# A change to a kernel

A Trainium2 kernel in raw Bass. Each change is traced through the code before it is run; then its result is given, and at the end why.

## The inputs

From the reference program:

~~~python
kernel_name = 'mk_decoder_postln_d2_seqx_r4_f53d2a'
~~~

The reference program's inputs, by name, type and shape:

~~~text
x: float32 [16, 128, 512]
ctx_2048: float32 [16, 128, 512]
pos_BxS2: int32 [16, 128]
itok_BxS_4096_4607: int32 [16, 128]
mask_BxS2_bk0: bool [16, 128]
L0_attn_A_log: float32 [512, 16]
L0_attn_x_proj_w: float32 [32, 512]
L0_attn_x_proj_b: float32 [32]
L0_attn_dt_proj_w: float32 [512, 512]
L0_attn_dt_proj_b: float32 [512]
L0_attn_out_proj_w: float32 [512, 512]
L0_attn_out_proj_b: float32 [512]
L0_xattn_Wq: float32 [2048, 512]
L0_xattn_Wk: float32 [512, 512]
L0_xattn_Wv: float32 [512, 512]
L0_xattn_Wo: float32 [512, 2048]
L0_xattn_q_norm_w: float32 [128]
L0_xattn_k_norm_w: float32 [128]
L0_ffn_W_g: float32 [2048, 512]
L0_ffn_W_u: float32 [2048, 512]
L0_ffn_W_d: float32 [512, 2048]
L1_attn_Wq: float32 [512, 512]
L1_attn_Wk: float32 [128, 512]
L1_attn_Wv: float32 [128, 512]
L1_attn_Wo: float32 [512, 512]
L1_xattn_norm_w: float32 [512]
L1_xattn_wq: float32 [512, 512]
L1_xattn_wk: float32 [512, 512]
L1_xattn_wv: float32 [512, 512]
L1_xattn_wo: float32 [512, 512]
L1_xattn_wg: float32 [512, 512]
L1_ffn_gate_w: float32 [64, 512]
L1_ffn_mask_up_w: float32 [8, 512, 8]
L1_ffn_gate_proj_w: float32 [8, 352, 512]
L1_ffn_up_proj_w: float32 [8, 352, 512]
L1_ffn_down_proj_w: float32 [8, 512, 352]
L1_ffn_inv_map: int32 [8, 8]
~~~

## The kernel

This version passes the check below. Parts that the changes do not touch are left out, as marked.

~~~python
import concourse.bass as bass
from concourse import mybir
from contextlib import ExitStack
F32 = mybir.dt.float32
BF16 = mybir.dt.bfloat16
I32 = mybir.dt.int32
U8 = mybir.dt.uint8
ALU = mybir.AluOpType
ACT = mybir.ActivationFunctionType
AX = mybir.AxisListType
P = 128
SEQS = 16
D = 512
KB = D // P
ROUND = 12582912.0
class Frame:
# ... lines 17 to 23 stand in the diff
        kept = [stack.enter_context(nc.semaphore(name, n)) for name, n in zip(names, free[lasting - 8:lasting])]
        self.ahead_loaded, self.xattn_first, self.ffn_signed = kept[:3]
# ... lines 26 to 32 left out
    def sb(self, name, shape, dt, stack=None):
        return (stack or self.stack).enter_context(self.nc.sbuf_tensor(name, shape, dt))
# ... lines 35 to 45 left out
class Count:
    def __init__(self, frame, name, per=1):
        self.sem, self.per = frame.sem(name), per
    def at(self, s, n=None):
        return s * self.per + (self.per if n is None else n)
class WeightLoader:
    def __init__(self, fr, st, tag, width=2048, buffers=2, stage=None, early=0, early_loaded=None):
        self.fr = fr
        self.early, self.early_loaded = early, early_loaded
        self.WIDTH, self.N = width, buffers
        self.stage = stage or [fr.sb(f"{tag}_wstage{j}", [P, self.WIDTH], F32, st)[:, :] for j in range(buffers)]
# ... lines 57 to 59 left out
    def add(self, dram, high, low, func=ACT.Copy):
        n = dram.shape[1]
        for a in range(0, n, self.WIDTH):
            b = min(n, a + self.WIDTH)
            self.chunks.append((dram[:, a:b], high[:, a:b], None if low is None else low[:, a:b], func))
    def sync(self, sp, low_done, first=0, last=None):
        for c, (src, _, low, _) in list(enumerate(self.chunks))[first:last]:
# ... lines 67 to 72 left out
    def scalar(self, act, first=0, last=None):
        for c, (src, high, _, func) in list(enumerate(self.chunks))[first:last]:
# ... lines 75 to 79 left out
    def vector(self, eng, low_done, first=0, last=None):
        if first:
            eng.wait_ge(low_done, first)
        for c, (src, high, low, _) in list(enumerate(self.chunks))[first:last]:
# ... lines 84 to 104 left out
    def __init__(self, fr, st, tag, eps=1e-5, r=None):
        self.fr, self.eps = fr, eps
# ... lines 107 to 143 left out
    def __init__(self, fr, st, tag, eps=1e-5):
        self.fr, self.eps = fr, eps
# ... lines 146 to 177 left out
    def __init__(self, fr, st, tag, least=None):
        self.fr, self.least = fr, least
# ... lines 180 to 203 left out
        self.fr = fr
        up, down = w_g.shape[1], w_d.shape[1]
# ... lines 206 to 219 left out
def stage_ffn(fr, w_g, w_u, w_d, *next_weights):
    nc = fr.nc
    H = w_g.shape[1] // KB
    HB = H // P
    TQ, QS = 4, SEQS // 4
    TW = QS * P
    CW = SignLoader.WIDTH
    with ExitStack() as st:
# ... lines 228 to 243 left out
        prod = [fr.sb(f"f_prod{j}", [P, TW], F32, st) for j in range(2)]
        pTh = [fr.sb(f"f_pTh{j}", [P, HB, TW], BF16, st) for j in range(2)]
        pTl = [fr.sb(f"f_pTl{j}", [P, HB, TW], BF16, st) for j in range(2)]
        ps_g = [fr.ps(f"f_psg{j}", [P, TW], F32, st) for j in range(2)]
        ps_u = [fr.ps(f"f_psu{j}", [P, TW], F32, st) for j in range(2)]
# ... lines 249 to 273 left out
        prod_done = Count(fr, "f_prodd", HB)
        high = Count(fr, "f_high", HB)
# ... lines 276 to 485 left out
        def _(pe):
# ... lines 487 to 498 left out
            def up(q, b):
                n = HB * q + b
                if b == 0:
                    pe.wait_ge(qT_ready.sem, qT_ready.at(QS * q + QS - 1))
                if q == 0 and b % per_chunk == 0:
                    pe.wait_ge(signed, 2 * (b // per_chunk) + 2)
                if n >= 2:
                    pe.wait_ge(scaled.sem, n - 1)
                for k in range(KB):
                    mm = pe.matmul(ps_g[b % 2][:, :], sg[:, b, k, :], qT[q % 2][:, k, :], start=k == 0, stop=k == KB - 1)
                mm.then_inc(g_done.sem, 1)
                if n >= 2:
                    pe.wait_ge(prod_done.sem, n - 1)
                for k in range(KB):
                    mm = pe.matmul(ps_u[b % 2][:, :], su[:, b, k, :], qT[q % 2][:, k, :], start=k == 0, stop=k == KB - 1)
                mm.then_inc(u_done.sem, 1)
# ... lines 515 to 527 left out
            def up_rows(b, s):
                if s == 0:
                    pe.wait_ge(signed, 2)
                cols = slice(s * P, (s + 1) * P)
# ... lines 532 to 561 left out
def stage_moe(fr, w_router, w_sections, inv_map, expert_id, part_mask, out, scale_dram):
    nc = fr.nc
    G, E = 8, 64
    GE = E // G
    IB = 3
    I = IB * P
    R = 2 * 4 * GE
    M = 2 * R
    S = len(SECTIONS)
    WCOLS = 2 * KB * I + IB * D + KB * M
    T = SEQS * P
    TQ = 4
    TW = T // TQ
    NB = [sec[0] for sec in SECTIONS]
    FIRST = [TQ * sum(NB[:c]) for c in range(S)]
    BLOCKS = [(c, q, b) for c in range(S) for q in range(TQ) for b in range(NB[c])]
    RING = 4
# ... lines 579 to 588 stand in the diff
        pmask = fr.sb("m_pmask", [M, 4], F32, st)
# ... lines 590 to 617 stand in the diff
            return buf[:, n:n + size].rearrange("p (k n) -> p k n", k=IB if kind == "down" else KB)
        stored = fr.sem("m_stored")
# ... lines 620 to 635 left out
        w_low = Count(fr, "m_wlow", 4)
# ... lines 637 to 639 left out
        scale_loaded = [fr.sem(f"m_scaleloaded{j}") for j in range(RING)]
        soft_turned = Count(fr, "m_softturned", 2)
        softT_ready = Count(fr, "m_softTready", 4)
        moved = Count(fr, "m_moved", 2)
        move_high = Count(fr, "m_movehigh", 2)
        move_low = Count(fr, "m_movelow", 2)
        move_mid = Count(fr, "m_movemid", 2)
        move_ready = Count(fr, "m_moveready", 2)
        up_done = Count(fr, "m_up")
        gated_done = Count(fr, "m_gatedd")
        raw_done = Count(fr, "m_rawd")
        prod_done = Count(fr, "m_prodd")
        a_high = Count(fr, "m_ahigh")
        a_low = Count(fr, "m_alow")
# ... lines 654 to 659 stand in the diff
        RT_SOFT = RT_B + 7
        PIECES = ((0, KB * I), (KB * I, 2 * KB * I), (2 * KB * I, WCOLS))
# ... lines 662 to 676 left out
        def rows(h):
            return slice(h * R, (h + 1) * R)
        def number(c, q, b):
# ... lines 680 to 685 stand in the diff
                if a < z:
                    yield a - b * P, z - b * P, group
        scale_count = []
        for n, (c, q, b) in enumerate(BLOCKS):
            before = scale_count[n - RING] if n >= RING else 0
# ... lines 691 to 693 left out
        def _(sp):
            sp.dma_start(router[:, :, :].rearrange("p k e -> p (k e)"), w_router).then_inc(router_in, 16)
            sp.dma_start(invi[:, :], inv_map).then_inc(small, 16)
            sp.dma_start(eid[:, :], expert_id).then_inc(small, 16)
            sp.dma_start(pmask[:, :], part_mask).then_inc(small, 16)
            def next_weights(c):
# ... lines 700 to 705 stand in the diff
            for q in range(TQ):
                sp.wait_ge(scale_copied, q + 1)
                sp.dma_start(scale_dram[:, q * TW:(q + 1) * TW], scale[q][0:G, :]).then_inc(scale_stored, 16)
            sp.wait_ge(scale_stored, 16 * TQ)
# ... lines 710 to 718 stand in the diff
            for q in range(TQ - 1):
# ... lines 720 to 726 left out
        def _(pool):
            def x_low(s):
                wait_float(pool, s)
                pool.wait_ge(xTh_ready.sem, xTh_ready.at(s))
                pool.tensor_tensor(xTl[:, :, s * P:(s + 1) * P], xTf[s % 4][:, :, :], xTh[:, :, s * P:(s + 1) * P],
                                   ALU.subtract).then_inc(xTl_pool.sem, 1)
            def w_low_part(c, j, piece):
                lo, hi = PIECES[piece]
                pool.wait_ge(w_high.sem, w_high.at(c, piece + 1))
                pool.tensor_tensor(wlo[j][:, lo:hi], stage[:, lo:hi], wh[j][:, lo:hi], ALU.subtract).then_inc(w_low.sem, 1)
                if piece == 2:
                    def last(buf):
# ... lines 739 to 748 stand in the diff
                                           ALU.subtract).then_inc(a_low.sem, 1)
                        piece = n - number(c, 1, 0)
                        if 0 <= piece < 3 and c + 1 < S:
                            w_low_part(c + 1, 1 - j, piece)
                    if q and c == S - 1:
                        ln.gpsimd(pool, q - 1)
            for s in range(SEQS):
                if not dve_low(s):
# ... lines 757 to 759 left out
            for c in range(S):
# ... lines 761 to 764 left out
        def _(act):
            def x_float(s):
# ... lines 767 to 770 left out
                act.activation(xTf[s % 4][:, :, :].rearrange("p k t -> p (k t)"), bank[s % 4][:, :], ACT.Copy).then_inc(float_act.sem, 1)
# ... lines 772 to 775 left out
            def w_high_part(c, j, piece):
# ... lines 777 to 780 left out
                act.activation(wh[j][:, lo:hi], stage[:, lo:hi], ACT.Copy).then_inc(w_high.sem, 1)
            def exponentials(h, part):
                half = slice(8 * h, 8 * h + 8)
                act.wait_ge(rt[h], (RT_A, RT_B)[part])
                act.activation((score, rep)[part][:, half, :], logits[:, half, :], ACT.Exp).then_inc(rt_exp[h], 1)
            def weights_turned(h):
                for q in (2 * h, 2 * h + 1):
                    act.wait_ge(we_turned, q + 1)
                    act.activation(weT[:, q * 512:(q + 1) * 512], bank[WET_BANKS[q]][0:E, :], ACT.Copy).then_inc(weT_ready, 1)
            def scales(h):
                for q in (2 * h, 2 * h + 1):
                    act.wait_ge(scale_done, q + 1)
                    act.activation(scale[q][0:G, :], bank[WET_BANKS[q]][0:G, :], ACT.Copy).then_inc(scale_copied, 1)
            def soft_half(c, j, h):
# ... lines 795 to 814 stand in the diff
                            for h in range(2):
                                soft_half(c + 1, 1 - j, h)
# ... lines 817 to 824 stand in the diff
                x_high(s)
# ... lines 826 to 841 left out
        def _(dve):
# ... lines 843 to 854 left out
            def step(h, ins):
# ... lines 856 to 889 left out
            def best(h):
# ... lines 891 to 896 left out
                half = slice(8 * h, 8 * h + 8)
# ... lines 898 to 901 left out
            def soft_shifted(h):
                half, cols = slice(8 * h, 8 * h + 8), slice(8 * h * G, 8 * (h + 1) * G)
# ... lines 904 to 913 left out
            def soft_parts(h):
                cols = slice(8 * h * G, 8 * (h + 1) * G)
# ... lines 916 to 924 left out
                for k in (0, 2, 3):
                    step(h, dve.tensor_copy(parts[:, :, k, :], exps))
                wait(h)
                step(h, dve.tensor_tensor(parts[:, :, 1, :], exps, parts[:, :, 0, :], ALU.subtract))
                assert n[h] == RT_SOFT, n
            def mover_rows(c, j):
# ... lines 931 to 937 stand in the diff
                        ins = dve.tensor_scalar(move_l[rows(h), lo:hi], move_l[rows(h), lo:hi], pmask[rows(h), k + 1:k + 2], None, ALU.mult)
                    ins.then_inc(move_mid.sem, 1)
                    dve.wait_ge(move_mid.sem, move_mid.at(c, h + 1))
                    for lo, hi, group in SECTIONS[c][1]:
                        k = 2 * (group - SECTIONS[c][2])
# ... lines 943 to 948 stand in the diff
                if dve_low(s):
# ... lines 950 to 965 left out
            def add_tile(c, q, t):
# ... lines 967 to 991 stand in the diff
                        mover_rows(c + 1, 1 - j)
                    if q and c == S - 1:
                        dve.wait_ge(added.sem, added.at(c, 4 * q))
# ... lines 995 to 1000 stand in the diff
                    ln.vector_end(dve, TQ - 2)
                dve.wait_ge(added.sem, added.at(S - 1, 4 * (TQ - 1) + t + 1))
# ... lines 1003 to 1007 left out
        def _(pe):
# ... lines 1009 to 1034 left out
            def scales(h):
                for q in (2 * h, 2 * h + 1):
                    pe.matmul(bank[WET_BANKS[q]][0:G, :], pickg[:, :], weT[:, q * TW:(q + 1) * TW],
                              start=True, stop=True).then_inc(scale_done, 1)
            def soft_half(c, h):
# ... lines 1040 to 1049 stand in the diff
                mm.then_inc(soft_turned.sem, 1)
            def mover_rows(c, j):
                w = NB[c] * P
# ... lines 1053 to 1064 stand in the diff
                return n >= 2 and n % 2 == 1
            def up_x(c, q, b, j, terms=("high", "low")):
                n = number(c, q, b)
                first = soft_first(n)
                tok = slice(q * TW, (q + 1) * TW)
                cols = slice(b * P, (b + 1) * P)
                for term in terms:
                    for h, (ps, kind) in enumerate(((ps_g, "gate"), (ps_u, "up"))):
                        out = ps[n % 2][:, :]
                        if c == 0 and n == 0:
                            pe.wait_ge((w_high if term == "high" else w_low).sem, h + 1)
# ... lines 1076 to 1084 left out
            def up_soft(c, q, b, j):
                n = number(c, q, b)
                if q in (0, 2) and b == 0:
                    pe.wait_ge(move_ready.sem, move_ready.at(c))
                    pe.wait_ge(softT_ready.sem, softT_ready.at(c, q + 2))
                first = soft_first(n)
                if first:
                    pe.wait_ge(raw_done.sem, raw_done.at(n - 2))
# ... lines 1093 to 1095 left out
                if not first:
                    mm.then_inc(up_done.sem, 1)
            def up(c, q, b, j):
                n = number(c, q, b)
                if n >= 2:
                    if not soft_first(n):
                        pe.wait_ge(raw_done.sem, raw_done.at(n - 2))
                    up_x(c, q, b, j)
                if not soft_first(n):
# ... lines 1105 to 1110 stand in the diff
                if t == 0:
                    pe.wait_ge(a_low.sem, a_low.at(number(c, q, nb - 1)))
                if c or s >= 2:
                    pe.wait_ge(added.sem, added.at(c, s - 1))
                for b in range(nb):
                    high, low = aTh[q % 2][:, b, t * P:(t + 1) * P], aTl[q % 2][:, b, t * P:(t + 1) * P]
                    pe.matmul(ps_d[t % 2][:, :], high, part(wh[j], "down")[:, b, :], start=(b == 0), stop=False)
                    pe.matmul(ps_d[t % 2][:, :], high, part(wlo[j], "down")[:, b, :], start=False, stop=False)
                    mm = pe.matmul(ps_d[t % 2][:, :], low, part(wh[j], "down")[:, b, :], start=False, stop=(b == nb - 1))
                mm.then_inc(down.sem, 1)
# ... lines 1121 to 1133 stand in the diff
                            for h in range(2):
                                soft_half(c + 1, h)
                    if q == 2 and c + 1 < S:
# ... lines 1137 to 1164 left out
def stage_xattn(fr, positions, freqs, norms, ctxT, wq, wk, wv, wo, next_g, next_u, next_d):
    nc = fr.nc
    HD, KV, GH = 128, 4, 4
    HH = HD // 2
# ... lines 1169 to 1181 left out
        xTh = [fr.sb(f"a_xTh{j}", [P, KB, P], BF16, st) for j in range(2)]
        xTl = [fr.sb(f"a_xTl{j}", [P, KB, P], BF16, st) for j in range(2)]
# ... lines 1184 to 1194 left out
        part = fr.sb("a_part", [P, 2, HH], F32, st)
# ... lines 1196 to 1211 left out
        top = fr.sb("a_top", [P, GH], F32, st)
# ... lines 1213 to 1216 left out
        aTh, aTl = (fr.sb(f"a_aT{n}", [P, 16, P], BF16, st) for n in "hl")
# ... lines 1218 to 1220 left out
        ps_v = fr.ps("a_psv", [P, 512], F32, st)
# ... lines 1222 to 1224 left out
        for src, h, l in ((wk, wkh[:, :, :].rearrange("p k n -> p (k n)"), wkl[:, :, :].rearrange("p k n -> p (k n)")),
                          (wq, wqh[:, :, :, :].rearrange("p g k n -> p (g k n)"), wql[:, :, :, :].rearrange("p g k n -> p (g k n)")),
                          (wv, wvh[:, :, :].rearrange("p k n -> p (k n)"), wvl[:, :, :].rearrange("p k n -> p (k n)"))):
# ... lines 1228 to 1247 left out
        summed = Count(fr, "a_summed", 6)
# ... lines 1249 to 1267 left out
        a_high = Count(fr, "a_ahigh", 4)
        a_low = Count(fr, "a_alow", 4)
# ... lines 1270 to 1789 left out
    turn(0, 0, first=True)
# ... lines 1791 to 1796 left out
def stage_ssm(fr, x_in, xT, w_dt, b_dt, w_x, b_x, w_out, b_out, a_log, next_k, next_q, bc_dram):
    nc = fr.nc
    N = a_log.shape[1] // KB
    TQ, QS = 4, 4
    TW = QS * P
    UNITS = N * QS
    RING, LAG = 8, 5
# ... lines 1804 to 1809 left out
        for src, (h, l) in ((w_dt, wdt), (w_x, wx), (w_out, wout)):
# ... lines 1811 to 1815 left out
        even = fr.sb("s_even", [P, P], BF16, st)
# ... lines 1817 to 1823 left out
        soft = fr.sb("s_soft", [P, KB, TW], F32, st)
# ... lines 1825 to 1834 left out
        ps_y = [fr.ps(f"s_psy{s}", [P, D], F32, st) for s in range(QS)]
# ... lines 1836 to 1862 left out
        weighted = fr.sem("s_weighted")
        summed = fr.sem("s_summed")
# ... lines 1865 to 1881 left out
        number = {j: i for i, j in enumerate(jobs)}
# ... lines 1883 to 1890 left out
        def bank(kind, q, i=0):
            return banks[slot[kind, q, i]]
        def full(kind, q, i=0):
# ... lines 1894 to 2306 left out
    def __init__(self, fr, st, tag, eps=1e-5):
        self.fr, self.eps = fr, eps
# ... lines 2309 to 2340 left out
def wait_of(eng, count, n, part=None):
# ... lines 2342 to 2351 left out
class PairCore:
    GH, HW = 4, 32
    def __init__(self, fr, st, tag, key_groups, ps_t, key_count, single):
        self.single, self.second, self.other = single, None, None
        self.fr, self.KG, self.ps_t = fr, key_groups, ps_t
        sb, ps = fr.sb, fr.ps
# ... lines 2358 to 2372 left out
        self.ps_v = ps(f"{tag}_psv", [P, 512], F32, st)
# ... lines 2374 to 2381 left out
        self.high = Count(fr, f"{tag}_high", 4)
# ... lines 2383 to 2408 left out
        mm = three(pe, out[:, :].rearrange("p (h t) -> p h t", h=4), (self.qTh[p][:, g, :], self.qTl[p][:, g, :]),
                   (self.kd[p][:, 0, :, k, :], self.kd[p][:, 1, :, k, :]), False, True)
# ... lines 2411 to 2487 left out
def stage_pair(fr, rope, causal, ctxT, x_q, x_k, x_v, x_o, x_g, norm, mask_row, mask_col):
    nc = fr.nc
    NQ, NK = 512, 128
    LAG = 4
# ... lines 2492 to 2494 left out
        bank = [fr.ps(f"b_bank{j}", [P, 512], F32, st) for j in range(3)]
# ... lines 2496 to 2517 left out
        core.second, mcore.second = mcore.prob, core.prob
# ... lines 2519 to 2522 left out
        for n, src in (("k", x_k), ("v", x_v), ("q", x_q), ("g", x_g), ("o", x_o)):
# ... lines 2524 to 2531 left out
        one = fr.sb("c_one", [P, P], BF16, st)
# ... lines 2533 to 2545 left out
        gate = [fr.sb(f"c_gate{j}", [P, D], F32, st) for j in range(2)]
        gated = fr.sb("c_gated", [P, D], F32, st)
# ... lines 2548 to 3169 left out
    def __init__(self, fr, st, tag, first, eps=1e-5):
        self.fr, self.first, self.eps = fr, first, eps
# ... lines 3172 to 3212 left out
    for first in range(0, groups, together):
# ... lines 3214 to 3223 left out
SECTIONS = moe_sections()
def layout(inputs):
# ... lines 3226 to 3278 left out
    for nb, parts, pair in SECTIONS:
        gate, up = np.zeros((2, 3 * P, D), np.float32)
# ... lines 3281 to 3286 left out
        mover = np.concatenate([np.tile(i["L1_ffn_mask_up_w"][g], (1, 4)) for g in (pair, pair + 1)] * 2, axis=1)
# ... lines 3288 to 3291 left out
    one = [[1, 0, 0, 0]] * 16 + [[0, 1, 0, 0]] * 8 + [[1, 0, 0, 0]] * 8
    two = [[0, 0, 1, 0]] * 16 + [[0, 0, 0, 1]] * 8 + [[0, 0, 1, 0]] * 8
    out["moe_mask"] = np.array((one + two) * 2, np.float32)
    return out
STAGES = {
# ... lines 3297 to 3305 left out
def decoder_program(nc, arrays, out):
# ... lines 3307 to 3310 left out
    with ExitStack() as stack:
        fr = Frame(nc, stack)
        setup(fr, arrays["c_ident"])
        with ExitStack() as lent, ExitStack() as shared:
            for n, name in enumerate(ORDER):
                stage, operands = STAGES[name]
# ... lines 3317 to 3328 left out
def kernel(**inputs):
# ... lines 3330 to 3336 stand in the diff
        host[f"in_{name}_dram"] = a
        arrays[name] = nc.dram_tensor(f"in_{name}_dram", a.shape, mybir.dt.from_np(a.dtype), kind="ExternalInput").ap()
    out = nc.dram_tensor("out_0_dram", OUT_SHAPE, F32, kind="ExternalOutput").ap()
# ... lines 3340 to 3342 left out
~~~

## The check

Each version is built for the chip and then run in the instruction-level simulator with its race detector on. The run must end, and the outputs must be finite and agree with the reference within bounds. A version can fail by a data race, a semaphore race, a deadlock, NaN or inf, wrong values, a read of memory that it has not written, or a refusal by the build. The simulator fills memory that was never written with NaN and refuses most reads of bytes that still belong to an earlier tile.

## Change 1, to the kernel above

~~~diff
--- before.py
+++ after.py
@@ -17,7 +17,7 @@
     def __init__(self, nc, stack):
         self.nc, self.stack = nc, stack
         free = sorted(nc.free_semaphores)
-        lasting, even = 11, 54
+        lasting, even = 11, 62
         self.banks = [free[lasting:lasting + even], free[lasting + even:]]
         self.numbers = iter(free[:lasting - 8])
         names = ["ahead_loaded", "xattn_first", "ffn_signed"] + [f"ffn_loaded{j}" for j in range(5)]
@@ -579,10 +579,15 @@
     with ExitStack() as st:
         ln = QuarterNorm(fr, st, "m")
         tail = TailNorm(fr, st, "mt", SEQS - 4)
-        router = fr.sb("m_router", [P, KB, E], F32, st)
-        invf = fr.sb("m_invf", [E, E], F32, st)
-        invi = fr.sb("m_invi", [E, E], I32, st)
-        wrap = fr.sb("m_wrap", [E, E], F32, st)
+        TH = TW // 2
+        early = fr.sb("m_early", [P, 8000], F32, st)
+        router = early[:, 7168:7424].rearrange("p (k e) -> p k e", k=KB)
+        invf, wrap = early[0:E, 7424:7488], early[0:E, 7488:7552]
+        invi = early[0:E, 7552:7616].bitcast(I32)
+        sums = early[:, 0:3 * 2 * 2 * TQ * TH // 2].bitcast(BF16).rearrange("p (i x k t) -> p i x k t", i=3, x=2, k=2)
+        gated = [early[:, 6144 + TW * j:6144 + TW * (j + 1)] for j in range(2)]
+        diff = [fr.sb(f"m_diff{j}", [P, 4, 2, 2, I], BF16, st) for j in range(2)]
+        partial = diff[0][:, :, :, :, :].rearrange("p i x k n -> p (i x k n)")[:, 0:4 * TH].bitcast(F32).rearrange("p (k t) -> p k t", k=2)
         eid = fr.sb("m_eid", [E, 1], F32, st)
         pick = fr.sb("m_pick", [E, E], F32, st)
         pickg = fr.sb("m_pickg", [E, G], F32, st)
@@ -590,28 +595,26 @@
         stage = fr.sb("m_stage", [P, WCOLS], F32, st)
         wh = [fr.sb(f"m_wh{j}", [P, WCOLS], BF16, st) for j in range(2)]
         wlo = [fr.sb(f"m_wl{j}", [P, WCOLS], BF16, st) for j in range(2)]
-        xTf = [fr.sb(f"m_xTf{j}", [P, KB, P], F32, st) for j in range(4)]
+        xTf = [early[:, 512 * j:512 * j + 512].rearrange("p (k t) -> p k t", k=KB) for j in range(4)]
         xTh = fr.sb("m_xTh", [P, KB, T], BF16, st)
         xTl = fr.sb("m_xTl", [P, KB, T], BF16, st)
-        logits = fr.sb("m_logits", [P, SEQS, E], F32, st)
-        score = fr.sb("m_score", [P, SEQS, E], F32, st)
-        rep = fr.sb("m_rep", [P, SEQS, E], F32, st)
-        top = fr.sb("m_top", [P, SEQS, 8], F32, st)
-        col = fr.sb("m_col", [P, SEQS * G], F32, st)
-        col2 = fr.sb("m_col2", [P, SEQS * G], F32, st)
-        weT = fr.sb("m_weT", [E, T], F32, st)
+        logits, score, rep = (early[:, 2048 + 1024 * n:3072 + 1024 * n].rearrange("p (s e) -> p s e", e=E) for n in range(3))
+        top = early[:, 7616:7744].rearrange("p (s e) -> p s e", e=8)
+        col, col2 = early[:, 7744:7872], early[:, 7872:8000]
+        weT = early[0:E, 5120:5120 + T]
         scale = [fr.sb(f"m_scale{j}", [P, TW], F32, st) for j in range(RING)]
         soft3 = fr.sb("m_soft3", [P, SEQS, G, 4, GE], BF16, st)
         softT = [fr.sb(f"m_softT{j}", [P, T], BF16, st) for j in range(2)]
         move_h = fr.sb("m_moveh", [M, I], BF16, st)
-        move_l = fr.sb("m_movel", [M, I], F32, st)
+        move_l = early[0:M, 7168:7168 + I]
+        change = [early[0:M, 7552 + I // 2 * j:7552 + I // 2 * (j + 1)].bitcast(BF16) for j in range(2)]
         move = [fr.sb(f"m_move{j}", [M, I], BF16, st) for j in range(2)]
-        gated = [fr.sb(f"m_gated{j}", [P, TW], F32, st) for j in range(2)]
         prod = [fr.sb(f"m_prod{j}", [P, TW], F32, st) for j in range(2)]
         aTh = [fr.sb(f"m_aTh{j}", [P, IB, TW], BF16, st) for j in range(2)]
         aTl = [fr.sb(f"m_aTl{j}", [P, IB, TW], BF16, st) for j in range(2)]
         bank = [fr.ps(f"m_bank{j}", [P, 512], F32, st) for j in range(8)]
         ps_g, ps_u, ps_d, ps_m = bank[0:2], bank[2:4], bank[4:6], bank[6:8]
+        ps_x, ps_v, ps_w, ps_z, ps_y = bank[0], bank[1], bank[2], bank[3], bank[6]
         def part(buf, kind):
             n, size = {"gate": (0, KB * I), "up": (KB * I, KB * I), "down": (2 * KB * I, IB * D),
                        "mover": (2 * KB * I + IB * D, KB * M)}[kind]
@@ -654,6 +657,16 @@
         down = Count(fr, "m_down", TQ * 4)
         added = Count(fr, "m_added", TQ * 4)
         pick_ready = fr.sem("m_pickready")
+        PLAIN = TQ * NB[0]
+        products = Count(fr, "m_products", 7)
+        joined = Count(fr, "m_joined", 7)
+        x_read = Count(fr, "m_xread")
+        move_pair = Count(fr, "m_movepair", 2)
+        summed = Count(fr, "m_summed", 14)
+        summed_high = Count(fr, "m_summedhigh", 4)
+        differed = Count(fr, "m_differed", 4)
+        diff_high = Count(fr, "m_diffhigh", 4)
+        diff_low = Count(fr, "m_difflow", 4)
         RT_A = 2
         RT_WE = RT_A + 4 + SEQS
         RT_B = RT_WE + 4
@@ -680,6 +693,18 @@
             return FIRST[c] + NB[c] * q + b
         def tiles_behind(b):
             return ((0, 1), (2, 3), ())[b]
+        def later_tiles(c, b):
+            return ((), (0, 1), (2, 3))[b] if NB[c] == 3 else ((), (0, 1, 2, 3))[b]
+        def tile_of(c, q, t):
+            return (c, q - 1, t) if q else (c - 1, TQ - 1, t)
+        def mixed(n):
+            return n - PLAIN
+        def mover_bank(c, h):
+            return ps_m[h] if c == 0 else ps_m[1]
+        FIRST_HALF, SECOND_HALF = slice(0, TH), slice(TH, TW)
+        LOW_ROWS, HIGH_ROWS = slice(0, 2), slice(2, 4)
+        def tokens(q, half):
+            return slice(q * TW + half * TH, q * TW + half * TH + TH)
         def scale_parts(c, b):
             for a, z, group in SECTIONS[c][1]:
                 a, z = max(a, b * P), min(z, b * P + P)
@@ -700,6 +725,8 @@
                 for k, (lo, hi) in enumerate(PIECES):
                     if c:
                         sp.wait_ge(w_low.sem, w_low.at(c - 1, k + 1))
+                    if c >= 2 and k == 0:
+                        sp.wait_ge(diff_low.sem, diff_low.at(c - 2))
                     sp.dma_start(stage[:, lo:hi], w_sections[c][:, lo:hi]).then_inc(w_loaded[k], 16)
             next_weights(0)
             next_weights(1)
@@ -710,9 +737,8 @@
             for n, (c, q, b) in enumerate(BLOCKS):
                 if n >= RING:
                     sp.wait_ge(prod_done.sem, prod_done.at(n - RING))
-                    last_c, last_q, last_b = BLOCKS[n - RING]
-                    if (last_q, last_b) == (2, 1) and last_c + 2 < S:
-                        next_weights(last_c + 2)
+                if (q, b) == (0, 0) and c and c + 1 < S:
+                    next_weights(c + 1)
                 for lo, hi, group in scale_parts(c, b):
                     sp.dma_start(scale[n % RING][lo:hi, :],
                                  scale_dram[group:group + 1, q * TW:(q + 1) * TW].broadcast_to([hi - lo, TW])).then_inc(scale_loaded[n % RING], 16)
@@ -739,10 +765,36 @@
                         return part(buf, "mover").rearrange("p k (g r e) -> p (k g) r e", r=4, e=GE)[:, :, 3, :]
                     pool.wait_ge(w_low.sem, w_low.at(c, 3))
                     pool.tensor_copy(last(wh[j]), last(wlo[j])).then_inc(w_low.sem, 1)
+            def halves(buf):
+                gate, up = part(buf, "gate"), part(buf, "up")
+                return gate[:, LOW_ROWS, :], gate[:, HIGH_ROWS, :], up[:, LOW_ROWS, :], up[:, HIGH_ROWS, :]
+            def w_differences(c, i):
+                b11, b21, b12, b22 = halves(stage)
+                if i == 0:
+                    pool.wait_ge(w_low.sem, w_low.at(c, 2))
+                    pool.tensor_tensor(b11, b12, b11, ALU.subtract).then_inc(differed.sem, 1)
+                    pool.wait_ge(differed.sem, differed.at(c - 1, 1))
+                    pool.tensor_tensor(b12, b22, b12, ALU.subtract).then_inc(differed.sem, 1)
+                else:
+                    pool.wait_ge(differed.sem, differed.at(c - 1, 2))
+                    pool.tensor_tensor(b22, b22, b11, ALU.subtract).then_inc(differed.sem, 1)
+                    pool.wait_ge(differed.sem, differed.at(c - 1, 3))
+                    pool.tensor_tensor(b21, b21, b22, ALU.subtract).then_inc(differed.sem, 1)
+            def w_difference_low(c, j, i):
+                b11, b21, b12, b22 = halves(stage)
+                for k in (2 * i, 2 * i + 1):
+                    pool.wait_ge(diff_high.sem, diff_high.at(c - 1, k + 1))
+                    pool.tensor_tensor(diff[j][:, k, 1, :, :], (b11, b12, b22, b21)[k], diff[j][:, k, 0, :, :],
+                                       ALU.subtract).then_inc(diff_low.sem, 1)
             def section(c, j):
                 for q in range(TQ):
                     for b in range(NB[c]):
                         n = number(c, q, b)
+                        i = n - number(c, 2, 0)
+                        if i in (0, 1) and c + 1 < S:
+                            w_differences(c + 1, i)
+                        if i in (2, 3) and c + 1 < S:
+                            w_difference_low(c + 1, 1 - j, i - 2)
                         pool.wait_ge(prod_done.sem, prod_done.at(n))
                         pool.wait_ge(a_high.sem, a_high.at(n))
                         pool.tensor_tensor(aTl[q % 2][:, b, :], prod[n % 2][:, :], aTh[q % 2][:, b, :],
@@ -795,20 +847,48 @@
                 act.wait_ge(soft_turned.sem, soft_turned.at(c, h + 1))
                 for n in range(2):
                     act.activation(softT[j][rows(n), h * 1024:(h + 1) * 1024],
-                                   ps_m[h][0:R, :].bitcast(BF16), ACT.Copy).then_inc(softT_ready.sem, 1)
+                                   mover_bank(c, h)[0:R, :].bitcast(BF16), ACT.Copy).then_inc(softT_ready.sem, 1)
             def mover_rows(c, j):
                 w = NB[c] * P
                 for h in range(2):
                     act.wait_ge(moved.sem, moved.at(c, h + 1))
-                    act.activation(move_h[rows(h), 0:w], ps_m[h][rows(h), 0:w], ACT.Copy).then_inc(move_high.sem, 1)
+                    act.activation(move_h[rows(h), 0:w], mover_bank(c, h)[rows(h), 0:w], ACT.Copy).then_inc(move_high.sem, 1)
+            def difference_high(c, j, i):
+                gate, up = part(stage, "gate"), part(stage, "up")
+                for k in (2 * i, 2 * i + 1):
+                    src = (gate[:, LOW_ROWS, :], up[:, LOW_ROWS, :], up[:, HIGH_ROWS, :], gate[:, HIGH_ROWS, :])[k]
+                    act.wait_ge(differed.sem, differed.at(c - 1, k + 1))
+                    if k == 0 and c >= 3:
+                        act.wait_ge(products.sem, products.at(mixed(number(c - 2, TQ - 1, NB[c - 2] - 1))))
+                    act.activation(diff[j][:, k, 0, :, :], src, ACT.Copy).then_inc(diff_high.sem, 1)
+            def sum_high(q, i):
+                act.wait_ge(summed.sem, summed.at(q, (3, 6, 9, 13)[i]))
+                out = sums[:, i, 0, :, q * TH:(q + 1) * TH] if i < 3 else xTh[:, LOW_ROWS, tokens(q, 1)]
+                act.activation(out, partial[:, :, :], ACT.Copy).then_inc(summed_high.sem, 1)
+            def a_high_part(c, q, b):
+                n = number(c, q, b)
+                act.wait_ge(prod_done.sem, prod_done.at(n))
+                act.activation(aTh[q % 2][:, b, :], prod[n % 2][:, :], ACT.Copy).then_inc(a_high.sem, 1)
+            def plain(c, q, b):
+                n = number(c, q, b)
+                act.wait_ge(up_done.sem, up_done.at(n))
+                act.activation(gated[n % 2][:, :], ps_g[n % 2][:, :], ACT.Silu).then_inc(gated_done.sem, 1)
+                a_high_part(c, q, b)
+            def joint(c, q, b):
+                n = number(c, q, b)
+                k = mixed(n)
+                act.wait_ge(products.sem, products.at(k, 1))
+                act.wait_ge(a_low.sem, a_low.at(n - 2))
+                act.activation(prod[n % 2][:, FIRST_HALF], ps_x[:, 0:TH], ACT.Copy).then_inc(x_read.sem, 1)
+                if k:
+                    a_high_part(*BLOCKS[n - 1])
+                act.wait_ge(joined.sem, joined.at(k, 6))
+                act.activation(gated[n % 2][:, :], gated[n % 2][:, :], ACT.Silu).then_inc(gated_done.sem, 1)
             def section(c, j):
                 for q in range(TQ):
                     for b in range(NB[c]):
                         n = number(c, q, b)
-                        act.wait_ge(up_done.sem, up_done.at(n))
-                        act.activation(gated[n % 2][:, :], ps_g[n % 2][:, :], ACT.Silu).then_inc(gated_done.sem, 1)
-                        act.wait_ge(prod_done.sem, prod_done.at(n))
-                        act.activation(aTh[q % 2][:, b, :], prod[n % 2][:, :], ACT.Copy).then_inc(a_high.sem, 1)
+                        (joint if c else plain)(c, q, b)
                         if c == 0 and n == 2:
                             soft_half(0, 0, 1)
                         if q == 2 and b == 0 and c + 1 < S:
@@ -817,8 +897,17 @@
                         piece = n - number(c, 0, 2)
                         if 0 <= piece < 3 and c + 1 < S:
                             w_high_part(c + 1, 1 - j, piece)
+                        i = n - number(c, 2, 0)
+                        if i in (1, 2) and c + 1 < S:
+                            difference_high(c + 1, 1 - j, i - 1)
+                        step = n - NB[0]
+                        if 0 <= step < 3 * TQ:
+                            for i in ((0, 1), (2,), (3,))[step % 3]:
+                                sum_high(step // 3, i)
                     if q == 2 and c + 1 < S:
                         mover_rows(c + 1, 1 - j)
+                if c == S - 1:
+                    a_high_part(*BLOCKS[-1])
             for s in range(SEQS):
                 if act_floats(s):
                     x_float(s)
@@ -931,7 +1020,7 @@
                 w = NB[c] * P
                 for h in range(2):
                     dve.wait_ge(move_high.sem, move_high.at(c, h + 1))
-                    dve.tensor_tensor(move_l[rows(h), 0:w], ps_m[h][rows(h), 0:w], move_h[rows(h), 0:w], ALU.subtract).then_inc(move_low.sem, 1)
+                    dve.tensor_tensor(move_l[rows(h), 0:w], mover_bank(c, h)[rows(h), 0:w], move_h[rows(h), 0:w], ALU.subtract).then_inc(move_low.sem, 1)
                     dve.wait_ge(move_low.sem, move_low.at(c, h + 1))
                     for lo, hi, group in SECTIONS[c][1]:
                         k = 2 * (group - SECTIONS[c][2])
@@ -943,6 +1032,9 @@
                         ins = dve.scalar_tensor_tensor(move[j][rows(h), lo:hi], move_h[rows(h), lo:hi], pmask[rows(h), k:k + 1],
                                                        move_l[rows(h), lo:hi], ALU.mult, ALU.add)
                     ins.then_inc(move_ready.sem, 1)
+                    if c:
+                        dve.wait_ge(move_ready.sem, move_ready.at(c, h + 1))
+                        dve.tensor_scalar(change[j][rows(h), 0:w], move[j][rows(h), 0:w], (1.0, -1.0)[h], None, ALU.mult).then_inc(move_pair.sem, 1)
             for s in range(SEQS):
                 if not act_floats(s):
                     x_float(s)
@@ -967,25 +1059,97 @@
                 s = 4 * q + t
                 dve.wait_ge(down.sem, down.at(c, s + 1))
                 dve.tensor_tensor(fr.X[:, s, :], ps_d[t % 2][:, :], fr.X[:, s, :], ALU.add).then_inc(added.sem, 1)
+            def weighted(n):
+                dve.wait_ge(raw_done.sem, raw_done.at(n))
+                dve.wait_ge(scale_loaded[n % RING], scale_count[n])
+                dve.tensor_tensor(prod[n % 2][:, :], prod[n % 2][:, :], scale[n % RING][:, :], ALU.mult).then_inc(prod_done.sem, 1)
+            def plain(c, q, b):
+                n = number(c, q, b)
+                dve.wait_ge(gated_done.sem, gated_done.at(n))
+                if n >= 2:
+                    dve.wait_ge(a_low.sem, a_low.at(n - 2))
+                dve.tensor_tensor(prod[n % 2][:, :], ps_u[n % 2][:, :], gated[n % 2][:, :], ALU.mult).then_inc(raw_done.sem, 1)
+                weighted(n)
+            def finish(n):
+                dve.wait_ge(gated_done.sem, gated_done.at(n))
+                dve.wait_ge(joined.sem, joined.at(mixed(n)))
+                dve.tensor_tensor(prod[n % 2][:, :], prod[n % 2][:, :], gated[n % 2][:, :], ALU.mult).then_inc(raw_done.sem, 1)
+                weighted(n)
+            def joint(c, q, b):
+                n = number(c, q, b)
+                k = mixed(n)
+                first, second = prod[n % 2][:, FIRST_HALF], prod[n % 2][:, SECOND_HALF]
+                gate_one, gate_two = gated[n % 2][:, FIRST_HALF], gated[n % 2][:, SECOND_HALF]
+                tiles = later_tiles(c, b)
+                def add(out, a, b, after, product):
+                    dve.wait_ge(products.sem, products.at(k, product))
+                    if after:
+                        dve.wait_ge(joined.sem, joined.at(k, after))
+                    dve.tensor_tensor(out, a[:, 0:TH], b, ALU.add).then_inc(joined.sem, 1)
+                dve.wait_ge(x_read.sem, x_read.at(k))
+                dve.wait_ge(a_low.sem, a_low.at(n - 2))
+                add(second, ps_z, first, 0, 2)
+                dve.wait_ge(raw_done.sem, raw_done.at(n - 2))
+                add(gate_two, ps_w, second, 1, 3)
+                if k:
+                    finish(n - 1)
+                add(gate_one, ps_x, first, 0, 5)
+                add(first, ps_v, second, 3, 4)
+                add(second, ps_v, gate_two, 4, 4)
+                for t in tiles[:len(tiles) // 2]:
+                    add_tile(*tile_of(c, q, t))
+                add(gate_two, ps_z, gate_two, 5, 6)
+                add(first, ps_y, first, 4, 7)
+                for t in tiles[len(tiles) // 2:]:
+                    add_tile(*tile_of(c, q, t))
+            def sum_step(q, n, out, a, b, op, after):
+                dve.wait_ge(summed.sem, summed.at(q, n))
+                for sem in after:
+                    dve.wait_ge(*sem)
+                dve.tensor_tensor(out, a, b, op).then_inc(summed.sem, 1)
+            def token_sums(q, i):
+                one, two = tokens(q, 0), tokens(q, 1)
+                here = slice(q * TH, (q + 1) * TH)
+                a11, a12, a21, a22 = ([x[:, k, t] for x in (xTh, xTl)] for t, k in
+                                      ((one, LOW_ROWS), (one, HIGH_ROWS), (two, LOW_ROWS), (two, HIGH_ROWS)))
+                t = partial[:, :, :]
+                high = (summed_high.sem, summed_high.at(q, i + 1))
+                if i == 0:
+                    sum_step(q, 0, t, a21[0], a22[0], ALU.add, ())
+                    sum_step(q, 1, t, t, a21[1], ALU.add, ())
+                    sum_step(q, 2, t, t, a22[1], ALU.add, ())
+                    sum_step(q, 3, sums[:, 0, 1, :, here], t, sums[:, 0, 0, :, here], ALU.subtract, (high,))
+                elif i == 1:
+                    sum_step(q, 4, t, t, a11[0], ALU.subtract, ())
+                    sum_step(q, 5, t, t, a11[1], ALU.subtract, ())
+                    dve.wait_ge(*high)
+                    dve.tensor_tensor(sums[:, 1, 1, :, here], t, sums[:, 1, 0, :, here], ALU.subtract).then_inc(summed.sem, 1)
+                elif i == 2:
+                    sum_step(q, 7, t, a12[0], t, ALU.subtract, ())
+                    sum_step(q, 8, t, t, a12[1], ALU.add, ())
+                    dve.wait_ge(*high)
+                    dve.tensor_tensor(sums[:, 2, 1, :, here], t, sums[:, 2, 0, :, here], ALU.subtract).then_inc(summed.sem, 1)
+                else:
+                    sum_step(q, 10, t, a11[0], a21[0], ALU.subtract, ())
+                    sum_step(q, 11, t, t, a11[1], ALU.add, ())
+                    sum_step(q, 12, t, t, a21[1], ALU.subtract, ())
+                    dve.wait_ge(*high)
+                    dve.tensor_tensor(a21[1], t, a21[0], ALU.subtract).then_inc(summed.sem, 1)
             def section(c, j):
                 for q in range(TQ):
                     for b in range(NB[c]):
                         n = number(c, q, b)
-                        dve.wait_ge(gated_done.sem, gated_done.at(n))
-                        if n >= 2:
-                            dve.wait_ge(a_low.sem, a_low.at(n - 2))
-                        dve.tensor_tensor(prod[n % 2][:, :], ps_u[n % 2][:, :], gated[n % 2][:, :],
-                                          ALU.mult).then_inc(raw_done.sem, 1)
-                        dve.wait_ge(raw_done.sem, raw_done.at(n))
-                        dve.wait_ge(scale_loaded[n % RING], scale_count[n])
-                        dve.tensor_tensor(prod[n % 2][:, :], prod[n % 2][:, :], scale[n % RING][:, :],
-                                          ALU.mult).then_inc(prod_done.sem, 1)
-                        if c or q:
-                            for t in tiles_behind(b):
-                                if q:
+                        if c:
+                            joint(c, q, b)
+                        else:
+                            plain(c, q, b)
+                            if q:
+                                for t in tiles_behind(b):
                                     add_tile(c, q - 1, t)
-                                else:
-                                    add_tile(c - 1, TQ - 1, t)
+                        step = n - NB[0]
+                        if 0 <= step < 3 * TQ:
+                            for i in ((0, 1), (2,), (3,))[step % 3]:
+                                token_sums(step // 3, i)
                         if b == 0 and q >= 2 and c == S - 1:
                             ln.vector_end(dve, q - 2)
                     if q == 2 and c + 1 < S:
@@ -995,6 +1159,7 @@
                         ln.vector(dve, q - 1)
             for c in range(S):
                 section(c, c % 2)
+            finish(len(BLOCKS) - 1)
             for t in range(4):
                 add_tile(S - 1, TQ - 1, t)
                 if t == 0:
@@ -1040,10 +1205,11 @@
                 g = SECTIONS[c][2]
                 if c:
                     pe.wait_ge(move_ready.sem, move_ready.at(c - 1))
+                    pe.wait_ge(softT_ready.sem, softT_ready.at(c, 2 * h))
                 else:
                     pe.wait_ge(move_ready.sem, move_ready.at(0))
                     pe.wait_ge(rt[h], RT_SOFT)
-                half = ps_m[h][0:R, :].bitcast(BF16)
+                half = mover_bank(c, h)[0:R, :].bitcast(BF16)
                 for t in range(8):
                     mm = pe.transpose(half[:, t * P:(t + 1) * P],
                                       soft3[:, 8 * h + t, g:g + 2, :, :].rearrange("p g k e -> p (g k e)"), fr.identb[:, :])
@@ -1053,12 +1219,14 @@
                 pe.wait_ge(w_low.sem, w_low.at(c))
                 if c == 0:
                     pe.wait_ge(scale_copied, 2)
+                else:
+                    pe.wait_ge(softT_ready.sem, softT_ready.at(c))
                 for h, kind in enumerate(("gate", "up")):
-                    if c:
-                        pe.wait_ge(softT_ready.sem, softT_ready.at(c, 2 * h + 2))
+                    if c and h:
+                        pe.wait_ge(move_low.sem, move_low.at(c, 1))
                     for k in range(KB):
                         for n, term in enumerate((wh, wlo)):
-                            mm = pe.matmul(ps_m[h][0:M, 0:w], part(wh[j], "mover")[:, k, :], part(term[j], kind)[:, k, 0:w],
+                            mm = pe.matmul(mover_bank(c, h)[0:M, 0:w], part(wh[j], "mover")[:, k, :], part(term[j], kind)[:, k, 0:w],
                                            start=(k == 0 and n == 0), stop=(k == KB - 1 and n == 1))
                     mm.then_inc(moved.sem, 1)
             def soft_first(n):
@@ -1105,6 +1273,61 @@
                     up_soft(c, q, b, j)
                 if n >= 2 and n % 2 == 0:
                     up_soft(*BLOCKS[n + 1], j)
+            def half_product(out, w, x, start, stop):
+                for k in range(2):
+                    for a, b in ((0, 0), (0, 1), (1, 0)):
+                        mm = pe.matmul(out, w[a][:, k, :], x[b][:, k, :], start=start and k + a + b == 0, stop=stop and k == 1 and a == 1)
+                return mm
+            def joint(c, q, b, j):
+                n = number(c, q, b)
+                k = mixed(n)
+                cols = slice(b * P, (b + 1) * P)
+                one, two = tokens(q, 0), tokens(q, 1)
+                here = slice(q * TH, (q + 1) * TH)
+                x, v, w, z, y = (m[:, 0:TH] for m in (ps_x, ps_v, ps_w, ps_z, ps_y))
+                a11, a12, s3, a22 = ([m[:, r, t] for m in (xTh, xTl)] for t, r in
+                                     ((one, LOW_ROWS), (one, HIGH_ROWS), (two, LOW_ROWS), (two, HIGH_ROWS)))
+                s1, s2, s4 = ([sums[:, i, m, :, here] for m in range(2)] for i in range(3))
+                b11, b21 = ([part(m[j], "gate")[:, r, cols] for m in (wh, wlo)] for r in (LOW_ROWS, HIGH_ROWS))
+                b22 = [part(m[j], "up")[:, HIGH_ROWS, cols] for m in (wh, wlo)]
+                t1, t3, t2, t4 = ([diff[j][:, i, m, :, cols] for m in range(2)] for i in range(4))
+                tiles = later_tiles(c, b)
+                def soft(out, h, tok):
+                    return pe.matmul(out, move[j][rows(h), cols], softT[j][rows(h), tok], start=False, stop=True)
+                def free(part):
+                    if k:
+                        pe.wait_ge(joined.sem, joined.at(k - 1, part))
+                if k == 0:
+                    pe.wait_ge(raw_done.sem, raw_done.at(n - 1))
+                free(3)
+                half_product(x, b11, a11, True, True).then_inc(products.sem, 1)
+                if b == 0 and q == 0:
+                    pe.wait_ge(diff_low.sem, diff_low.at(c - 1))
+                if b == 0 and c == 1:
+                    pe.wait_ge(summed.sem, summed.at(q))
+                free(6)
+                half_product(z, t2, s2, True, True).then_inc(products.sem, 1)
+                free(2)
+                half_product(w, t3, s3, True, False)
+                if q in (0, 2) and b == 0:
+                    pe.wait_ge(move_pair.sem, move_pair.at(c - 1))
+                    pe.wait_ge(softT_ready.sem, softT_ready.at(c, q + 2))
+                soft(w, 1, two).then_inc(products.sem, 1)
+                free(5)
+                half_product(v, t1, s1, True, True).then_inc(products.sem, 1)
+                pe.wait_ge(x_read.sem, x_read.at(k))
+                half_product(x, b21, a12, True, False)
+                soft(x, 0, one).then_inc(products.sem, 1)
+                pe.wait_ge(joined.sem, joined.at(k, 1))
+                half_product(z, t4, a22, True, False)
+                pe.matmul(z, change[j][:, cols], softT[j][:, two], start=False, stop=True).then_inc(products.sem, 1)
+                for t in tiles[:len(tiles) // 2]:
+                    down_tile(*tile_of(c, q, t), j if q else 1 - j)
+                free(7)
+                half_product(y, b22, s4, True, False)
+                soft(y, 1, one).then_inc(products.sem, 1)
+                for t in tiles[len(tiles) // 2:]:
+                    down_tile(*tile_of(c, q, t), j if q else 1 - j)
             def down_tile(c, q, t, j):
                 s = 4 * q + t
                 nb = NB[c]
@@ -1121,13 +1344,13 @@
             def section(c, j):
                 for q in range(TQ):
                     for b in range(NB[c]):
-                        up(c, q, b, j)
-                        if c or q:
-                            for t in tiles_behind(b):
-                                if q:
+                        if c:
+                            joint(c, q, b, j)
+                        else:
+                            up(c, q, b, j)
+                            if q:
+                                for t in tiles_behind(b):
                                     down_tile(c, q - 1, t, j)
-                                else:
-                                    down_tile(c - 1, TQ - 1, t, 1 - j)
                         if c == 0 and q == 0 and b == 2:
                             soft_half(0, 1)
                         if q == 2 and b == 0 and c + 1 < S:
@@ -3330,7 +3553,7 @@
     import numpy as np
     import concourse.bacc as bacc
     from concourse.bass_utils import run_bass_kernel_spmd
-    nc = bacc.Bacc("TRN2", target_bir_lowering=False, num_devices=1, dynamic_dma_scratch_size=1024)
+    nc = bacc.Bacc("TRN2", target_bir_lowering=False, num_devices=1, dynamic_dma_scratch_size=512)
     host, arrays = {}, {}
     for name, array in layout(inputs).items():
         a = np.ascontiguousarray(array)
~~~

### Trace

1. Hunks in order.
- Frame: `even` 54 to 62, so the two semaphore banks split differently.
- Buffers: one `early` [P, 8000] F32 now holds router, inv maps, xTf, logits, weT, sums, gated, move_l and change. `diff` is new; `partial` lies in diff[0].
- Banks: x, v, w, z, y = 0, 1, 2, 3, 6; movers of c>=1 use bank 7 only.
- Ten new Counts, plus helper functions.
- SP: `next_weights(c+1)` moves to block (0,0) of each c>=1, with a diff_low wait.
- Pool: differences in `stage`, and their low parts.
- ACT, DVE, PE: `joint` replaces the plain product for c>=1; token sums run at n = 3..14; a final `finish` is added.
- DMA scratch: 1024 to 512.

2. Layout of `early`. sums needs 3·2·2·1024 bf16 = 6144 words, then gated to 7168. Router is 7168:7424, inv pieces reach 7616, top 7744, col 7872, col2 8000. move_l is 7168:7552 and change reaches 7552+384 = 7936. All stay inside 8000.

3. Does gated (6144:7168) destroy weT (5120:7168)? ACT writes gated[0] at n=0. DVE `weighted(0)` needs scales, which SP loads after `scale_stored, 16 * TQ`, so after ACT's scales(1). ACT's section shows no such call, so it precedes the section, and it waits `scale_done, q + 1`, posted by the reading matmul. Closed.

4. Do sums overwrite live routing data? The first sums write is at n=3. ACT waits summed 3, and DVE by then has waited a_low(1), posted by Pool after its x_low work. soft3 is complete, since PE waits RT_SOFT. No live reader remains. move_l over router depends on where mover_rows(0) stands; that call is left out.

5. Space. stage, wh and wlo 61440; xTh and xTl 32768; scale, soft3, softT 24576; move_h, move, prod 6400; aTh and aTl 12288; small 308; early 32000; diff 24576. Sum 194356, plus X (16·512·4 = 32768, its declaration unseen) = 227124 of 229376. That leaves 2252 bytes before scratch, norms and identities. The sizes of norms and identities are left out, so the total cannot be formed; it is tight. The same holds for the semaphore banks' remainder.

6. Token sums. Increments per q: 4 + 3 + 3 + 4 = 14, equal to the Count's per. ACT waits (3, 6, 9, 13), exactly when partial is ready. Step 4 rewrites partial after step 3, which waited summed_high 1. Steps 7, 10 and the next q's 0 follow the same way. Arithmetic: S1 = A21+A22, S2 = S1−A11, S4 = A12−S2, S3 = A11−A21.

7. S3 overwrites xTh/xTl second tokens. For q=0 this is n=5, after up_done(5), so PE's reads for q=0 (n<=2) are complete. For q=3 it is n=14, while section 1 reads q=0 tokens. PE waits `summed.at(q)` = 56 before using q=3's S3.

8. partial against diff[0]: section 2's difference is written by ACT at (1,2,1). ACT's joints there wait on joined values that DVE posts after n=14's last sum. Section 1 uses diff[1]. Closed.

9. Pool differences: b11 = B12−B11 = T1; b12 = B22−B12 = T3; b22 = B22−T1 = T2; b21 = B21−T2 = −T4. PE takes t1, t3, t2, t4 from indices 0..3 in that order. Each later step waits differed. They begin after w_low(c,2), so pieces 0 and 1 have been read by ACT and Pool. With two blocks per q, piece 2 is still due at (2,0), but it touches other columns.

10. Joint arithmetic: U2 = z + P1; U3 = w + U2; gate one = P1 + P2; up one = v + U2, later + P3; up two = v + U3; gate two = U3 − P4. Soft terms: w carries up-soft into U3, and `change` (+move0, −move1) turns it into gate-soft in C21. x gets gate, y gets up. Right.

11. PSUM reuse, k=0: `raw_done.at(n - 1)` = 12 covers banks 0..3. For k>=1, free(3) covers x, free(6) z, free(2) w, free(5) v, free(7) y. Those numbers match DVE's seven adds. The second x waits x_read.at(k); the second z waits joined 1. Products are posted x, z, w, v, x, z, y, as the adds number them. Each add has one PSUM input.

12. SBUF hazards: prod[n%2] is rewritten after a_low(n−2) on both ACT and DVE. gate_two waits raw_done(n−2). Silu waits joined 6, finish waits joined 7.

13. Deadlock at n=13: ACT copies x, then wants prod_done(12). DVE posts it from finish(12), after adds 1 and 2 of n=13, needing products 2 and 3; PE gives these without ACT beyond x_read. a_low(12) is then available for n=14. In `down_tile`, t=0 at b=1 needs a_low(n−2), available. Tiles two apart wait added, and DVE adds the first half before add 6. It moves.

14. SP at (c,0,0) waits diff_low.at(c−1). With two blocks per q Pool does its last pair at block n−1, ahead of prod_done(n−1), and needs a_low(n−2). Scales for n−1 are already issued. No cycle. Since `k == 0` comes first on SP, later pieces are covered too.

15. Bank 7: soft_half(c,1) waits softT_ready(c,2); mover h=0 waits the full softT_ready; h=1 waits move_low(c,1), which follows ACT's high copy. ACT and DVE both reach mover_rows after q=2, with PE's products already done. No loop of waits.

16. wh[1−j] down part for c+1 is written at (1,1) with three blocks or (2,0) with two. The tiles of c−1 ended in q=0, and ACT has since waited a later product; matmuls complete in program order, as the Trainium skill's TensorE page states. diff reuse for c>=3 waits the products of section c−2.

17. End: DVE `finish(len(BLOCKS) - 1)` precedes the last tiles; ACT then gives the last a_high and Pool the a_low for down. In the last section vector_end(q−2) runs after finish of (q−1,last), so Pool can reach its norm part.

18. Weighing: no fault follows from the printed lines. The riskiest access is the in-place S3 in xTh/xTl, closed by `pe.wait_ge(summed.sem, summed.at(q))` and the block order. What remains is unseen space, the semaphore split, and the place of mover_rows(0). A pass is expected.

Verdict before the run: it passes the check (chance of passing: 80 in 100).

### Result

The version passed the check. It also gave the right result on a Trainium2 chip.

## Why change 1 passed

A near version deadlocked:

~~~text
DeadlockException: Deadlock detected!
simulate(): machine quiescent with 8 timeline(s) still parked — deadlock:
  Core 0: DVE waits for PE, PE waits for PL, PL waits for DVE.
  The program has branches, so an instruction said to be still to come may never run.
  Core 0: DVE is stuck at I-26950 (TensorTensor, kernel.py:1088): m_products (Sem164) is 225 and must be >= 226. PE I-31518 (Matmult, kernel.py:1279) would add 1, but comes 6 instructions after I-31512, where PE is stuck; 306 more instructions would add to it.
[cut]
~~~

From that version to this one:

~~~diff
--- before.py
+++ after.py
@@ -791,4 +791,9 @@
                     for b in range(NB[c]):
                         n = number(c, q, b)
+                        i = n - number(c, 2, 0)
+                        if i in (0, 1) and c + 1 < S:
+                            w_differences(c + 1, i)
+                        if i in (2, 3) and c + 1 < S:
+                            w_difference_low(c + 1, 1 - j, i - 2)
                         pool.wait_ge(prod_done.sem, prod_done.at(n))
                         pool.wait_ge(a_high.sem, a_high.at(n))
@@ -798,9 +803,4 @@
                         if 0 <= piece < 3 and c + 1 < S:
                             w_low_part(c + 1, 1 - j, piece)
-                        i = n - number(c, 2, 0)
-                        if i in (0, 1) and c + 1 < S:
-                            w_differences(c + 1, i)
-                        if i in (2, 3) and c + 1 < S:
-                            w_difference_low(c + 1, 1 - j, i - 2)
                     if q and c == S - 1:
                         ln.gpsimd(pool, q - 1)
~~~

The easiest place to break was Pool's order at the end of a two-block section. There `i = n - number(c, 2, 0)` reaches 3 only at the last block, (3,1). `w_difference_low` at i = 3 posts the last two `diff_low` increments. PE needs them all at the next section's first block: `pe.wait_ge(diff_low.sem, diff_low.at(c - 1))` precedes product 2. DVE posts `prod_done` of the last block only in `finish(n - 1)`, after adds that wait for products 2 and 3.

The passing version puts `if i in (2, 3) and c + 1 < S:` ahead of `pool.wait_ge(prod_done.sem, prod_done.at(n))`, so Pool asks only for the earlier block's work.

The near version puts it after that wait. Its message shows `m_products` at 225 = 7·32 + 1: at k = 32 (n = 44) only product 1 is posted. DVE wants 226. PE stands 6 instructions before the increment, at the start of a six-matmul product. It waits for PL, and the only wait between products 1 and 2 that Pool serves is the one on `diff_low`; PL waits for DVE, and the only semaphore of DVE's that Pool's printed section code waits on is `prod_done`, here that of block 43. A first two-block section ending there fits 32 = 12 + 12 + 8; the section sizes themselves are not printed. With three blocks, i = 3 falls at (3,0) and the cycle does not close. The rule comes from the code's waits and the message.

The trace in hindsight. The forecast was right. Step 14 decided it: "Pool does its last pair at block n−1, ahead of prod_done(n−1), and needs a_low(n−2)" is exactly the order that the near version lacked. It was raised for SP's wait; PE's own wait on `diff_low`, the one in the message's cycle, was not quoted. Step 13 had the other half, `finish(12)` behind products 2 and 3.

One count is false: step 1 speaks of "Ten new Counts", but the diff adds nine (`products`, `joined`, `x_read`, `move_pair`, `summed`, `summed_high`, `differed`, `diff_high`, `diff_low`); nothing in the forecast hangs on it. The other steps stand, and the recount of their numbers agrees: 194356 and 227124 bytes with 2252 left, 14 sums per q, 56 at q = 3, and the product order x, z, w, v, x, z, y.

Steps 4 and 5 rested on left-out lines: the place of `mover_rows` for section 0, the other buffers and the semaphore split. The result settles these doubts for this build and these inputs.

To carry over. When a software pipeline delays a block's finish into the next block, list every helper job on the other queues that the next block's first products need. Check, for the shortest section too, that each is issued before its queue waits for the delayed finish.
